# A change to a kernel

A Trainium2 kernel in raw Bass. Each change is traced through the code before it is run; then its result is given, and at the end why.

## The inputs

From the reference program:

~~~python
kernel_name = 'mk_seq_preln_d1_jaxref_r2_b5c8cb'
~~~

The reference program's inputs, by name, type and shape:

~~~text
L0_attn_x: float32 [4, 2048, 512]
L0_attn_conv_w: float32 [512, 1, 4]
L0_attn_conv_b: float32 [512]
L0_attn_Win: float32 [512, 80]
L0_attn_b_in: float32 [80]
L0_attn_Wout: float32 [16, 512]
L0_attn_b_out: float32 [512]
L0_attn_A_log: float32 [16]
L0_ffn_w_router: float32 [512, 64]
L0_ffn_b_router: float32 [64]
L0_ffn_we_gate: float32 [64, 512, 256]
L0_ffn_we_up: float32 [64, 512, 256]
L0_ffn_we_down: float32 [64, 256, 512]
L0_ffn_ws_gate: float32 [512, 256]
L0_ffn_ws_up: float32 [512, 256]
L0_ffn_ws_down: float32 [256, 512]
~~~

## The kernel

This version passes the check below. Parts that the changes do not touch are left out, as marked.

~~~python
from contextlib import ExitStack
import concourse.bass as bass
from concourse import mybir
ALU = mybir.AluOpType
ACT = mybir.ActivationFunctionType
AX = mybir.AxisListType
F32 = mybir.dt.float32
F32R = mybir.dt.float32r
BF16 = mybir.dt.bfloat16
I32 = mybir.dt.int32
U32 = mybir.dt.uint32
P = 128
B, L, D = 4, 2048, 512
T = B * L
DC = D // P
N_STATE, TAPS = 16, 4
PROJ = 3 * N_STATE
E, F, TOPK = 64, 256, 8
# ... lines 19 to 22 left out
LN_EPS = 1e-5
A_EPS = 1e-4
ROW = D + E
NB = T // P
TILES = T * TOPK // P + E
TABLE = (TILES // P + 1) * P
SUB = 4
# ... lines 30 to 35 stand in the diff
    if not isinstance(count, int) or count > 0:
        eng.wait_ge(sem, count)
def peeled(eng, n, body):
    body(0)
    with eng.Fori(1, n - 1) as i:
        body(i)
# ... lines 42 to 58 stand in the diff
        R = B * N_STATE
        block = ctx.enter_context(nc.Block())
        @block.gpsimd
        def _(pool):
            nc.gpsimd.memset(k.bias_raw[:], 0.0).then_inc(cleared, 1)
            nc.gpsimd.memset(k.ident[:], 0.0).then_inc(cleared, 1)
            nc.gpsimd.memset(k.tri[:], 1.0).then_inc(cleared, 1)
# ... lines 66 to 68 left out
            nc.gpsimd.iota(ahead_i[:], [[1, NB]], base=0, channel_multiplier=-1).then_inc(made, 1)
            nc.gpsimd.iota(left_i[:], [[0, P]], base=NB, channel_multiplier=-1).then_inc(made, 1)
            nc.gpsimd.iota(slot_i[:], [[1, P]], base=0, channel_multiplier=0).then_inc(made, 1)
            nc.gpsimd.iota(block_i[:], [[0, 1]], base=0, channel_multiplier=1).then_inc(made, 1)
            nc.gpsimd.iota(row_i[:], [[1, TABLE]], base=0, channel_multiplier=0).then_inc(made, 1)
            nc.gpsimd.iota(rank_i[:], [[P, TABLE]], base=0, channel_multiplier=1).then_inc(made, 1)
            nc.gpsimd.iota(k.tile_i[:], [[P, TILES // P + 1]], base=0, channel_multiplier=1).then_inc(made, 1)
            pool.wait_ge(cleared, 4)
            nc.gpsimd.affine_select(out=k.ident[:], in_=k.ident[:], compare_op=ALU.not_equal, fill=1.0,
                                    base=0, pattern=[[-1, P]], channel_multiplier=1).then_inc(made, 1)
            for tri in (k.tri, k.neg_tri):
                nc.gpsimd.affine_select(out=tri[:], in_=tri[:], compare_op=ALU.is_ge, fill=0.0,
                                        base=0, pattern=[[1, P]], channel_multiplier=-1).then_inc(made, 1)
        @block.vector
        def _(dve):
            nc.vector.memset(k.zeros[:], 0.0).then_inc(dve_made, 1)
# ... lines 85 to 92 stand in the diff
            nc.vector.tensor_copy(k.tile_f[:], k.tile_i[:])
            nc.vector.tensor_copy(block_f[:], block_i[:])
            dve.drain()
            nc.vector.tensor_scalar(k.last_weight[:, P - 1:P], k.rank_row[:, 0:1], 1.0, None, ALU.add)
            nc.vector.tensor_copy(k.ahead[:], ahead[:])
            nc.vector.tensor_scalar(k.is_ahead[:], ahead[:], 1.0, None, ALU.min)
            nc.vector.tensor_scalar(block_i[:], block_i[:], SUB - 1, None, ALU.bitwise_and)
            nc.vector.tensor_scalar(is_first[:], block_f[:], 0.0, float((SUB - 1) * L - P), ALU.is_equal, ALU.mult)
            dve.drain()
            nc.vector.tensor_copy(in_group[:], block_i[:])
            dve.drain()
            nc.vector.tensor_scalar(step[:], in_group[:], 0.0, float(P - SUB * L), ALU.is_equal, ALU.mult)
            dve.drain()
# ... lines 106 to 112 stand in the diff
            for b in range(B):
                for at in (0, R):
                    sp.dma_start(k.wout_raw[at + N_STATE * b:at + N_STATE * (b + 1), b, :], k.Wout).then_inc(k.wout_loaded, 16)
            sp.wait_ge(cleared, 1)
            for at in (R, R + 32):
                for b in range(B):
                    sp.dma_start(k.bias_raw[at:at + 1, b, :], k.b_out.unsqueeze(0)).then_inc(k.wout_loaded, 16)
            sp.dma_start(k.router_bias[:], k.b_router.partition_broadcast(P)).then_inc(k.wout_loaded, 16)
            sp.dma_start(k.rows[T:T + P, :], k.zeros[:]).then_inc(k.zeros_stored, 16)
            sp.dma_start(k.out[T:T + P, :], k.zeros[:, 0:D]).then_inc(k.zeros_stored, 16)
def ssm_inputs(nc, k):
    QT = 4
    QL = L // QT
    HB = 64
    with ExitStack() as ctx:
        def sb(name, shape, dt=F32):
            return ctx.enter_context(nc.sbuf_tensor(name, shape, dt))
        def ps(name, shape, dt=F32):
            return ctx.enter_context(nc.psum_tensor(name, shape, dt))
        def sem(name):
            return ctx.enter_context(nc.semaphore("a_" + name))
# ... lines 134 to 149 left out
        turned = [ps(f"a_turned{i}", [P, DC, P]) for i in range(4)]
        product = [ps(f"a_product{i}", [P, QL]) for i in range(2)]
        bias_ps = ps("a_bias_ps", [P, 1])
# ... lines 153 to 173 left out
        def _(sp):
# ... lines 175 to 178 left out
            for j in range(2):
                sp.dma_start(b_pair[0:N_STATE, j:j + 1], k.b_in[0:N_STATE].unsqueeze(1)).then_inc(w_loaded, 16)
# ... lines 181 to 237 left out
        def _(pe):
# ... lines 239 to 241 left out
            for c in range(DC):
                last = nc.tensor.matmul(bias_ps[0:PROJ, :], win48[:, c, :], conv_b[:, c:c + 1],
                                        start=(c == 0), stop=(c == DC - 1))
            last.then_inc(bias_summed, 1)
            def turn(b, q):
                for s in range(SUB):
# ... lines 248 to 250 left out
                    for c in range(DC):
                        last = nc.tensor.transpose(turned[s][:, c, :], xn[:, s, c * P:(c + 1) * P], k.ident[:])
                    last.then_inc(turned_done, 1)
            def project(b, q):
                pe.wait_ge(xnT_ready, NT * b + min(SUB * (q + 1) + 1, NT) + SUB)
                pe.wait_ge(proj_ready, QT * b + q + 1)
                for pair in range(2):
                    for c in range(DC):
                        at = QL * q + 2 * pair
                        last = nc.tensor.matmul(product[q % 2][:], wtap[:, pair, c, :], xnT[:, c, at:at + QL],
                                                start=(pair == 0 and c == 0), stop=(pair == 1 and c == DC - 1))
                last.then_inc(product_done, 1)
# ... lines 263 to 269 left out
        def _(act):
            for j, w in enumerate((k.ws_gate, k.ws_up)):
# ... lines 272 to 279 left out
            def keep_turned(b, q):
                act.wait_ge(product_done, QT * b + min(q + 2, QT))
                for s in range(SUB):
                    i = NT * b + SUB * q + s
                    act.wait_ge(turned_done, i + 1 + SUB)
                    at = 1 + P * (SUB * q + s)
                    nc.scalar.activation(xnT[:, :, at:at + P], turned[s][:], ACT.Identity).then_inc(xnT_ready, 1)
            def keep_product(b, q):
                act.wait_ge(product_done, QT * b + q + 1 + QT)
                if q == 0:
                    after(act, proj_stored, 96 * b)
                nc.scalar.activation(proj[:, QL * q:QL * (q + 1)], product[q % 2][:], ACT.Identity,
                                     bias=bias[:]).then_inc(proj_ready, 1)
            def batch(b):
# ... lines 294 to 301 left out
                for j in range(3):
                    for half in range(2):
                        at = HB * half + N_STATE * j
                        act.dma_start(k.proj[half, j, b], proj[at:at + N_STATE, half:L + half]).then_inc(proj_stored, 16)
            peeled(act, B, batch)
def scan_states(nc, k):
    R = B * N_STATE
    H = L // 2
    with ExitStack() as ctx:
        def sb(name, shape, dt=F32):
            return ctx.enter_context(nc.sbuf_tensor("s_" + name, shape, dt))
        def sem(name):
            return ctx.enter_context(nc.semaphore("s_" + name))
# ... lines 315 to 346 left out
        def _(sp):
            for at in range(0, P, N_STATE):
                sp.dma_start(a_log[at:at + N_STATE, :], k.A_log.unsqueeze(1)).then_inc(a_loaded, 16)
            def load(j, half, sem):
                rows = k.proj[half, j].rearrange("b n l -> (b n) l")
                for late in range(2):
                    sp.dma_start(part[R * late:R * late + R, j, half, :],
                                 rows[:, H * late:H * late + H]).then_inc(sem, 16)
# ... lines 355 to 402 left out
        def _(v):
# ... lines 404 to 461 left out
            for late in range(2):
                cols = slice(H * late, H * late + H)
# ... lines 464 to 466 left out
def token_tiles(nc, k):
    G = L // P
    with ExitStack() as ctx:
        def sb(name, shape, dt=F32):
            return ctx.enter_context(nc.sbuf_tensor("t_" + name, shape, dt))
        def ps(name, shape, dt=F32):
            return ctx.enter_context(nc.psum_tensor("t_" + name, shape, dt))
        def sem(name):
            return ctx.enter_context(nc.semaphore("t_" + name))
# ... lines 476 to 510 left out
        g_open = sb("g_open", [P, SUB, GROUPS])
        masked = sb("masked", [P, SUB, E])
        top = sb("top", [P, SUB, TOPK])
        struck = sb("struck", [P, SUB, E])
        chosen = sb("chosen", [P, 2, SUB, E], BF16)
        picked = sb("picked", [P, SUB, E])
        partial = sb("partial", [P, SUB, E // 2])
# ... lines 518 to 524 stand in the diff
        ps_h = ps("ps_h", [P, FC, P])
        ps_gu = [ps(f"ps_gu{i}", [P, 2, F]) for i in range(2)]
        ps_o = ps("ps_o", [P, D])
        ps_count = ps("ps_count", [E, SUB, P])
        first_y = (ps_y[:], ps_o[:], ps_gu[0][:].rearrange("p j f -> p (j f)"), ps_gu[1][:].rearrange("p j f -> p (j f)"))
        x_loaded = [sem(f"x_loaded{i}") for i in range(SUB)]
        chs_ready = sem("chs_ready")
# ... lines 532 to 559 left out
        ranks_loaded = sem("ranks_loaded")
        block = ctx.enter_context(nc.Block())
        rows = k.rows[0:T, :].rearrange("(b j p) d -> b j p d", j=G, p=P)
        out = k.out[0:T, :].rearrange("(b j p) d -> b j p d", j=G, p=P)
        def walk(eng, step):
            def pair(n, first, last):
                for half in range(2):
                    g = 2 * n + half
                    behind = half if first else 2
                    ahead = 1 - half if last else 2
                    for s in range(SUB):
                        step(g, half, s, behind, ahead)
# ... lines 572 to 577 left out
        def _(sp):
# ... lines 579 to 581 left out
            def store_xn(g, half, s):
                sp.wait_ge(normed, SUB * g + s + 1)
                sp.dma_start(rows[s, g, :, 0:D], xn[:, half, s, :]).then_inc(xn_stored[half], 16)
            def store_weights(g):
                sp.wait_ge(weights_ready, g + 1)
                for s in range(SUB):
                    sp.dma_start(rows[s, g, :, D:ROW], weights[:, s, :]).then_inc(weights_stored, 16)
            def store_counts(g, half):
                sp.wait_ge(counts_kept, g + 1)
# ... lines 591 to 597 stand in the diff
            def step(g, half, s, behind, ahead):
                if ahead >= 2:
                    load_x(g + 2, s)
                if ahead >= 1 and s >= 2:
                    for t in (2 * s - 4, 2 * s - 3):
                        store_xn(g + 1, 1 - half, t)
                if s >= 2:
# ... lines 605 to 616 left out
            walk(sp, step)
# ... lines 618 to 622 left out
            for half, g in enumerate((G - 2, G - 1)):
                store_counts(g, half)
            for half in range(2):
                sp.wait_ge(counts_stored[half], 16 * G // 2)
            load_ranks(SUB * (G - 2), NB)
            for g in (G - 2, G - 1):
                store_weights(g)
            for s in range(SUB):
                sp.wait_ge(out_stored[s], 16 * G)
# ... lines 632 to 638 stand in the diff
                pool.wait_ge(var_ready, g + 1)
                after(pool, normed, SUB * g)
                nc.gpsimd.tensor_tensor(rstd[:], var_eps[:], k.nhalf[:], ALU.pow).then_inc(rstd_ready, 1)
            def weigh(g, half):
                pool.wait_ge(chosen_ready, g + 1)
                after(pool, weights_ready, g)
                nc.gpsimd.tensor_tensor(picked[:], scores[:, half], chosen[:, half], ALU.mult)
# ... lines 646 to 658 left out
                after(pool, weights_stored, 16 * SUB * g)
                nc.gpsimd.tensor_tensor(weights[:], picked[:], total[:].unsqueeze(2).to_broadcast([P, SUB, E]),
                                        ALU.mult).then_inc(weights_ready, 1)
            def step(g, half, s, behind, ahead):
                if s == 1 and ahead >= 1:
# ... lines 664 to 669 left out
            walk(pool, step)
            weigh(G - 1, 1)
        @block.tensor
        def _(pe):
# ... lines 674 to 689 left out
            def turn_x(g, half, s):
# ... lines 691 to 694 left out
                for c in range(DC):
                    last = nc.tensor.transpose(ps_x[:, c, :], chunks[:, c, :], k.ident[:])
                last.then_inc(xt_done, 1)
            def gate_up(g, s, turned):
# ... lines 699 to 701 left out
                for j, (x, w) in enumerate(((xT_high, k.w_gu_high), (xT_high, k.w_gu_low), (xT_low, k.w_gu_high))):
# ... lines 703 to 706 left out
                    for c in range(DC):
                        last = nc.tensor.matmul(ps_gu[s % 2][:], x[:, s % 2, c, :], w[:, :, c, :],
                                                start=(j == 0 and c == 0), stop=(j == 2 and c == DC - 1))
                last.then_inc(gu_done, 1)
            def route(g, s):
# ... lines 712 to 714 left out
                for c in range(DC):
                    last = nc.tensor.matmul(ps_r[:, s, :], xT[:, s % 2, c, :],
                                            k.w_r[:, c, :], start=(c == 0), stop=(c == DC - 1))
                last.then_inc(r_done, 1)
            def down(g, s):
# ... lines 720 to 722 left out
                for j, (x, w) in enumerate(((hT_high, k.w_down_high), (hT_high, k.w_down_low), (hT_low, k.w_down_high))):
                    if x is hT_low:
                        pe.wait_ge(hT_low_ready, i + 2)
                    for c in range(FC):
                        last = nc.tensor.matmul(ps_o[:], x[:, s % 2, c, :], w[:, c, :],
                                                start=(j == 0 and c == 0), stop=(j == 2 and c == FC - 1))
                last.then_inc(o_done, 1)
            def turn_h(g, s):
# ... lines 731 to 734 left out
                for c in range(FC):
                    last = nc.tensor.transpose(ps_h[:, c, :], chunks[:, c, :], k.ident[:])
                last.then_inc(ht_done, 1)
            def count(g, half):
                pe.wait_ge(chosen_ready, g + 1)
                after(pe, counts_kept, g)
                for s in range(SUB):
# ... lines 742 to 747 left out
                    last = nc.tensor.matmul(ps_count[:, s, :], chosen[:, half, s, :], k.tri[:], start=True,
                                            stop=previous is None)
                    if previous is not None:
                        last = nc.tensor.matmul(ps_count[:, s, :], previous, k.neg_tri[:], start=False, stop=True)
                last.then_inc(counted, 1)
            def step(g, half, s, behind, ahead):
                if s < 2 and ahead >= 1:
# ... lines 755 to 757 left out
                elif ahead >= 1:
# ... lines 759 to 763 left out
                if s < 2 and ahead >= 1:
# ... lines 765 to 782 left out
            walk(pe, step)
# ... lines 784 to 787 left out
        def _(act):
# ... lines 789 to 792 left out
            def copy_states(g, half):
                after(act, y_done, SUB * (g - 1))
                nc.scalar.copy(chs[:, half], k.states[:, :, bass.ds(P * g, P)].bitcast(F32)).then_inc(chs_ready, 1)
            def normalize(g, half, s):
                if s == 0:
                    act.wait_ge(shift_ready, g + 1)
                    after(act, xn_stored[half], 8 * SUB * (g - half))
# ... lines 800 to 813 left out
            def score(g, half, s):
                i = SUB * g + s
                act.wait_ge(r_done, i + 1)
                if s == 0:
                    after(act, weights_ready, g - 1)
# ... lines 819 to 824 left out
            def keep_counts(g, half):
                act.wait_ge(counted, g + 1)
                after(act, counts_stored[half], 8 * (g - half))
                nc.scalar.copy(counts[:, half], ps_count[:]).then_inc(counts_kept, 1)
            def step(g, half, s, behind, ahead):
                if s == 1 and behind >= 2:
                    keep_counts(g - 2, half)
                if s == 1 and ahead >= 2:
                    copy_states(g + 2, half)
                if s >= 2 and ahead >= 1:
# ... lines 835 to 838 left out
                elif ahead >= 1:
# ... lines 840 to 847 left out
                elif ahead >= 1:
# ... lines 849 to 857 left out
            walk(act, step)
# ... lines 859 to 862 left out
        def _(v):
# ... lines 864 to 908 left out
            def finish(g, half, s):
                i = SUB * g + s
                v.wait_ge(o_done, i + 3)
                after(v, out_stored[s], 16 * g)
                nc.vector.tensor_tensor(y_out[:, s, :], x1[:, half, s, :], ps_o[:], ALU.add).then_inc(out_made, 1)
            def group_scores(g, half):
                v.wait_ge(scored, SUB * (g + 1) + SUB)
                nc.vector.tensor_tensor(biased[:], scores[:, half], k.router_bias[:].unsqueeze(1).to_broadcast(
# ... lines 917 to 936 left out
            def open_groups():
# ... lines 938 to 941 left out
                fourth = gsorted[:, :, TOP_GROUPS - 1:TOP_GROUPS].to_broadcast([P, SUB, GROUPS])
# ... lines 943 to 951 left out
                nc.vector.scalar_tensor_tensor(out=g_tied[:], in0=g_rank[:], scalar=float(TOP_GROUPS), in1=g_tied[:],
# ... lines 953 to 955 left out
            def choose(g, half):
                v.drain()
                nc.vector.tensor_tensor(
                    masked[:].rearrange("p s (g e) -> p (s g) e", e=GSIZE),
                    biased[:].rearrange("p s (g e) -> p (s g) e", e=GSIZE),
                    g_open[:].rearrange("p s g -> p (s g)").unsqueeze(2).to_broadcast([P, SUB * GROUPS, GSIZE]),
# ... lines 962 to 969 left out
                after(v, counted, g)
                after(v, weights_ready, g - 1)
                nc.vector.tensor_tensor(chosen[:, half], struck[:], masked[:], ALU.not_equal).then_inc(chosen_ready, 1)
            def step(g, half, s, behind, ahead):
                if s < 2 and ahead >= 1:
# ... lines 975 to 981 left out
                if s < 2 and ahead >= 1:
                    residual(g + 1, 1 - half, 2 * s + 1)
                    spread(g + 1, 1 - half, (2 * s, 2 * s + 1))
                if s == 1 and ahead >= 1:
                    variance()
                if s == 2 and ahead >= 1:
# ... lines 988 to 990 left out
                elif ahead >= 1:
# ... lines 992 to 1010 left out
            walk(v, step)
# ... lines 1012 to 1017 left out
def tile_table(nc, k):
    Q = TILES // P + 1
    with ExitStack() as ctx:
        def sb(name, shape, dt=F32):
            return ctx.enter_context(nc.sbuf_tensor("q_" + name, shape, dt))
        ones = sb("ones", [P, E])
        begun_i = sb("begun_i", [P, E], I32)
        tiles = sb("tiles", [P, E])
        used = sb("used", [P, E])
        upto = sb("upto", [P, E])
        last = sb("last", [P, 1])
        this = sb("this", [P, Q])
        before = sb("before", [P, Q])
# ... lines 1031 to 1033 left out
        first = sb("first", [P, Q])
        order_i = sb("order_i", [P, Q], I32)
        place_i = sb("place_i", [P, Q], I32)
# ... lines 1037 to 1041 left out
        order_of = sb("order_of", [P, E])
        two_before = sb("two_before", [P, Q])
        freed = sb("freed", [P, Q])
        reused = sb("reused", [P, Q])
        table = sb("table", [P, Q, 3], I32)
        ends = sb("ends", [E, 1])
        begins = sb("begins", [E, 1])
# ... lines 1049 to 1066 stand in the diff
        begins_made = ctx.enter_context(nc.semaphore("q_begins_made"))
        spread_out = ctx.enter_context(nc.semaphore("q_spread_out"))
        block = ctx.enter_context(nc.Block())
        @block.vector
        def _(v):
            nc.vector.memset(ones[:], 1.0)
            v.wait_ge(totalled, 1)
            nc.vector.tensor_scalar(begun_i[:], ps_total[:], float(P - 1), None, ALU.add)
# ... lines 1075 to 1083 left out
            nc.vector.tensor_scalar(last[:], upto[:, E - 1:E], -1.0, None, ALU.add)
            nc.vector.tensor_scalar(before[:], k.tile_f[:], -1.0, None, ALU.add)
            v.drain()
            nc.vector.tensor_scalar(this[:], k.tile_f[:], last[:], None, ALU.min)
            nc.vector.tensor_scalar(before[:], before[:], last[:], None, ALU.min)
            nc.vector.tensor_scalar(alive[:], k.tile_f[:], last[:], None, ALU.is_le)
            nc.vector.tensor_scalar(this_row[:], k.tile_row[0:E, :], last[0:E, :], None, ALU.min)
            v.wait_ge(upto_turned, 1)
            nc.vector.tensor_copy(ends[:], ps_turned[:, 0, 0:1])
            v.drain()
            nc.vector.tensor_tensor(begins[:], ends[:], ps_turned[:, 1, 0:1], ALU.subtract)
            v.drain()
            nc.vector.tensor_scalar(of_tile[:], this_row[:], begins[:], None, ALU.is_ge)
            nc.vector.tensor_scalar(begins[:], begins[:], float(P), None, ALU.mult)
            v.drain()
            nc.vector.scalar_tensor_tensor(out=of_tile[:], in0=this_row[:], scalar=ends[:], in1=of_tile[:],
# ... lines 1100 to 1106 stand in the diff
                for j, (tile, what, of) in enumerate(((this, expert, ones), (this, order, used),
                                                      (before, order_before, used), (this, first, tiles))):
                    nc.vector.scalar_tensor_tensor(out=scrap[:, 4 * q + j, :], in0=upto[:], scalar=tile[:, q:q + 1],
                                                   in1=of[:], op0=ALU.is_le, op1=ALU.mult, accum_out=what[:, q:q + 1])
            nc.vector.tensor_tensor(order_of[:], order_of[:], used[:], ALU.subtract)
            v.drain()
# ... lines 1113 to 1123 left out
            nc.vector.tensor_tensor(first[:], first[:], k.tile_f[:], ALU.subtract)
            nc.vector.tensor_scalar(place_i[:], order_i[:], WSLOTS - 1, None, ALU.bitwise_and)
            nc.vector.tensor_tensor(new[:], order_before[:], before[:], ALU.max)
            v.drain()
            nc.vector.tensor_tensor(first[:], first[:], alive[:], ALU.mult)
            nc.vector.tensor_copy(place[:], place_i[:])
            nc.vector.scalar_tensor_tensor(out=new[:], in0=expert[:], scalar=2.0, in1=new[:], op0=ALU.mult, op1=ALU.add)
            v.drain()
            nc.vector.scalar_tensor_tensor(out=table[:, :, 0], in0=new[:], scalar=float(WSLOTS), in1=place[:],
                                           op0=ALU.mult, op1=ALU.add)
            nc.vector.scalar_tensor_tensor(out=table[:, :, 1], in0=first[:], scalar=1.0, in1=k.tile_f[:],
                                           op0=ALU.add, op1=ALU.add)
            nc.vector.scalar_tensor_tensor(out=table[:, :, 2], in0=freed[:], scalar=1.0, in1=reused[:],
                                           op0=ALU.add, op1=ALU.add)
# ... lines 1138 to 1159 stand in the diff
        @block.sync
        def _(sp):
            sp.wait_ge(made, 1)
            sp.dma_start(k.table.rearrange("(q p) f -> p q f", p=P), table[:]).then_inc(stored, 16)
            sp.wait_ge(stored, 16)
            sp.dma_start(k.tiles[:], k.table.rearrange("t f -> (t f)").unsqueeze(0)).then_inc(stored, 16)
            sp.wait_ge(stored, 32)
def expert_tiles(nc, k):
# ... lines 1168 to 1171 left out
    with ExitStack() as ctx:
        def sb(name, shape, dt=F32):
            return ctx.enter_context(nc.sbuf_tensor("e_" + name, shape, dt))
        def ps(name, shape, dt=F32):
            return ctx.enter_context(nc.psum_tensor("e_" + name, shape, dt))
        def sem(name):
            return ctx.enter_context(nc.semaphore("e_" + name))
# ... lines 1179 to 1181 left out
        w_high = sb("w_high", [P, WSLOTS, W], F32R)
        w_low = sb("w_low", [P, WSLOTS, W], F32R)
        x_ids = sb("x_ids", [P, UNROLL], U32)
        y_ids = sb("y_ids", [P, UNROLL], U32)
        x = sb("x", [P, XS, ROW])
        weight = sb("weight", [P, SHORT])
        xT_high = sb("xT_high", [P, 2, DC, P], F32R)
        xT_low = sb("xT_low", [P, 2, DC, P], F32R)
        silu = sb("silu", [P, 2, F])
        h = sb("h", [P, 2, F])
# ... lines 1192 to 1198 stand in the diff
        tile_ids = sb("tile_ids", [P, TABLE])
        ps_x = ps("ps_x", [P, DC, P])
        ps_gu = [ps(f"ps_gu{i}", [P, 2, F]) for i in range(2)]
        ps_h = ps("ps_h", [P, FC, P])
        ps_find = [ps(f"ps_find{i}", [P, 2, P + 2]) for i in range(2)]
        ps_y = [ps(f"ps_y{i}", [P, D]) for i in range(2)]
        w_loaded = [sem(f"w_loaded{i}") for i in range(WS)]
# ... lines 1206 to 1217 left out
        PARTS = (slice(0, DOWN), slice(DOWN, W))
# ... lines 1219 to 1232 left out
        def walk(eng, step):
            for s in range(UNROLL):
                step(s, s)
            with eng.Fori(1, TILES // UNROLL - 1) as n:
                for s in range(UNROLL):
                    step(UNROLL * n + s, s)
            for s in range(UNROLL):
                step(TILES - UNROLL + s, s)
        def short_walk(eng, step):
            for i in range(UNROLL):
                step(i, i % SHORT, lambda ahead, i=i: (i + ahead) % UNROLL)
            with eng.Fori(UNROLL // SHORT, (TILES - UNROLL) // SHORT) as n:
                even = eng.snap((n & 1) * SHORT, min_val=0, max_val=SHORT)
                odd = eng.snap(SHORT - even, min_val=0, max_val=SHORT)
                for s in range(SHORT):
                    step(SHORT * n + s, s,
                         lambda ahead, s=s: ((even, odd)[(s + ahead) // SHORT % 2] + (s + ahead) % SHORT))
            for i in range(TILES - UNROLL, TILES):
                step(i, i % SHORT, lambda ahead, i=i: (i + ahead) % UNROLL)
        def exists(i):
            return not isinstance(i, int) or 0 <= i < TILES
        def entry(eng, i, field, most):
            return eng.value_load(k.tiles[0:1, bass.ds(3 * i + field, 1)], min_val=min(field, 1),
                                  max_val=most)
        class Words:
            def __init__(self, eng):
                self.eng, self.held = eng, [None] * UNROLL
            def load(self, i, s):
                if exists(i):
                    word = entry(self.eng, i, 0, 2 * WSLOTS * E - 1)
                    self.held[s % UNROLL] = [self.eng.snap(word & (WSLOTS - 1)), word]
            def place(self, s):
                return self.held[s][0]
            def is_new(self, s):
                return (self.held[s][1] & WSLOTS) > 0
            def expert(self, s):
                return self.held[s][1] // (2 * WSLOTS)
        def split_weights(eng, words, s, move):
            half = eng.snap(words.place(s) & 1)
# ... lines 1272 to 1274 left out
        def _(sp):
            words = Words(sp)
            def load_weights(i, s):
                words.load(i, s)
                e = sp.snap(words.expert(s), min_val=0, max_val=E - 1)
                half = sp.snap(words.place(s) & 1)
                after(sp, w_high_ready[0], i - WS + 1)
                sp.wait_ge(w_low_ready[1], entry(sp, i, 2, TILES + 2))
                sp.sem_inc(sp_begun, 1)
                for at, w in ((0, k.we_gate), (DC * F, k.we_up), (DOWN, k.we_down)):
                    sp.dma_start(w_raw[:, bass.ds(half, 1), at:at + DC * F],
                                 w[bass.ds(e, 1)].rearrange("o (p c) f -> p o (c f)", p=P),
# ... lines 1287 to 1290 left out
            def step(i, s):
# ... lines 1292 to 1298 left out
            walk(sp, step)
# ... lines 1300 to 1302 left out
        def _(pool):
            def gather(i, s):
                pool.wait_ge(ids_ready, i + 1)
                after(pool, xt_done, i - XS + 1)
                after(pool, weight_ready, i - XS + 1)
                pool.sem_inc(pool_begun, 1)
                pool.indirect_dma_start(x[:, s % XS, :], None, k.rows, bass.IndirectOffsetOnAxis(x_ids[:, s:s + 1], 0)) \
                    .then_inc(gathered[s % XS], 16)
            def add(i, s):
                first = entry(pool, i, 1, TILES)
                pool.wait_ge(y_made, i + 1)
                pool.wait_ge(retired, first)
                pool.sem_inc(pool_begun, 1)
                pool.indirect_dma_start(k.out, bass.IndirectOffsetOnAxis(y_ids[:, s:s + 1], 0), y[:, s % YS, :], None,
                                        compute_op=ALU.add).then_inc(added[s % YS], 16)
            def step(i, s):
# ... lines 1319 to 1324 left out
            walk(pool, step)
# ... lines 1326 to 1330 left out
        def _(pe):
            words = Words(pe)
            def turn_x(i, s):
                pe.wait_ge(gathered[s % XS], 16 // XS * (i - s % XS) + 16)
                after(pe, xT_low_ready, i)
                chunks = x[:, s % XS, 0:D].rearrange("p (q c) -> p c q", c=DC)
                for c in range(DC):
# ... lines 1338 to 1344 stand in the diff
                for t, e in enumerate(experts):
                    last = nc.tensor.matmul(ps_find[t // 2][:, t % 2, :], past[:, t, :],
                                            k.ranks[:, bass.ds(e, 1), :].rearrange("j o t -> j (o t)"), start=True,
                                            stop=True)
                    if t % 2 == 1:
                        last.then_inc(found, 2)
            def gate_up(i, s):
                place = words.place(s)
                high, low = (w[:, bass.ds(place, 1), 0:DOWN].rearrange("p o (j c f) -> p c (o j) f", j=2, c=DC)
# ... lines 1354 to 1356 left out
                after(pe, h_made, i - 1)
                n = 0
                for x, w in ((xT_high, high), (xT_high, low), (xT_low, high)):
                    if x is xT_low:
                        pe.wait_ge(xT_low_ready, i + 1)
                    for c in range(DC):
                        last = nc.tensor.matmul(ps_gu[s % 2][:], x[:, s % 2, c, :], w[:, c], start=(n == 0),
# ... lines 1364 to 1367 left out
                last.then_inc(gu_done, 1)
            def down(i, s):
                place = words.place(s)
                high, low = (w[:, bass.ds(place, 1), DOWN:W].rearrange("p o (c d) -> p c (o d)", c=FC)
# ... lines 1372 to 1374 left out
                after(pe, y_made, i - 1)
                n = 0
                for x, w in ((hT_high, high), (hT_high, low), (hT_low, high)):
                    if x is hT_low:
                        pe.wait_ge(hT_low_ready, i + 1)
                    for c in range(FC):
                        last = nc.tensor.matmul(ps_y[s % 2][:], x[:, s % 2, c, :], w[:, c], start=(n == 0),
                                                stop=(n == 3 * FC - 1))
                        n += 1
                last.then_inc(y_done, 1)
            def turn_h(i, s):
                pe.wait_ge(h_made, i + 1)
                after(pe, hT_low_ready, i)
                chunks = h[:, s % 2, :].rearrange("p (q c) -> p c q", c=FC)
                for c in range(FC):
                    last = nc.tensor.transpose(ps_h[:, c, :], chunks[:, c, :], k.ident[:])
                last.then_inc(ht_done, 1)
# ... lines 1392 to 1402 left out
            def step(i, s):
# ... lines 1404 to 1418 left out
            walk(pe, step)
# ... lines 1420 to 1423 left out
        def _(act):
            words = Words(act)
            def split_high(i, s, part):
                if part == 0:
                    act.wait_ge(w_loaded[s % WS], 48 // WS * (i - s % WS) + 48)
                    after(act, gu_done, i - WSLOTS + 1)
                else:
                    after(act, y_done, i - WSLOTS + 1)
                act.sem_inc(act_begun, 1)
                split_weights(act, words, s, lambda half, place: nc.scalar.copy(
                    w_high[:, bass.ds(place, 1), PARTS[part]], w_raw[:, bass.ds(half, 1), PARTS[part]]))
                act.drain().then_inc(w_high_ready[part], 1)
            def keep_x(i, s, slot):
                e = act.snap(words.expert(s), min_val=0, max_val=E - 1)
                act.wait_ge(xt_done, i + 1)
                after(act, gu_done, i - 1)
                nc.scalar.copy(xT_high[:, s % 2], ps_x[:]).then_inc(xT_high_ready, 1)
                after(act, retired, i - YS + 2)
                nc.scalar.copy(y_ids[:, bass.ds(slot, 1)], tile_ids[:, bass.ds(i, 1)])
                after(act, y_made, i - SHORT + 1)
                nc.scalar.copy(weight[:, s % SHORT:s % SHORT + 1],
                               x[:, bass.ds(slot, 1), bass.ds(e + D, 1)].rearrange("p o d -> p (o d)")) \
                    .then_inc(weight_ready, 1)
            def activate(i, s):
                act.wait_ge(gu_done, i + 1)
                after(act, h_made, i - 1)
                nc.scalar.activation(silu[:, s % 2, :], ps_gu[s % 2][:, 0, :], ACT.Silu).then_inc(silu_ready, 1)
            def keep_h(i, s):
                act.wait_ge(ht_done, i + 1)
                after(act, y_done, i - 1)
                nc.scalar.copy(hT_high[:, s % 2], ps_h[:]).then_inc(hT_high_ready, 1)
            def take_ids(i, column):
                act.wait_ge(picked, i + 1)
                nc.scalar.copy(x_ids[:, bass.ds(column, 1)], tile_ids[:, bass.ds(i, 1)]).then_inc(ids_ready, 1)
            def step(i, s, slot):
# ... lines 1459 to 1479 left out
            short_walk(act, step)
            keep_h(TILES - 1, SHORT - 1)
        @block.vector
        def _(v):
            words = Words(v)
            def split_low(i, s, part):
                v.wait_ge(w_high_ready[part], i + 1)
                v.sem_inc(dve_begun, 1)
                split_weights(v, words, s, lambda half, place: nc.vector.tensor_tensor(
                    w_low[:, bass.ds(place, 1), PARTS[part]], w_raw[:, bass.ds(half, 1), PARTS[part]],
                    w_high[:, bass.ds(place, 1), PARTS[part]].bitcast(F32), ALU.subtract))
                v.drain().then_inc(w_low_ready[part], 1)
            def keep_low(i, s):
                v.wait_ge(xT_high_ready, i + 1)
                after(v, gu_done, i - 1)
                nc.vector.tensor_tensor(xT_low[:, s % 2], ps_x[:], xT_high[:, s % 2].bitcast(F32),
                                        ALU.subtract).then_inc(xT_low_ready, 1)
            def keep_h_low(i, s):
                v.wait_ge(hT_high_ready, i + 1)
                after(v, y_done, i - 1)
                nc.vector.tensor_tensor(hT_low[:, s % 2], ps_h[:], hT_high[:, s % 2].bitcast(F32),
                                        ALU.subtract).then_inc(hT_low_ready, 1)
            def hidden(i, s):
                v.wait_ge(silu_ready, i + 1)
                after(v, ht_done, i - 1)
                nc.vector.tensor_tensor(h[:, s % 2, :], silu[:, s % 2, :], ps_gu[s % 2][:, 1, :],
                                        ALU.mult).then_inc(h_made, 1)
            def scale(i, s, slot):
                v.wait_ge(y_done, i + 1)
                v.wait_ge(weight_ready, i + 1)
                after(v, retired, i - YS + 2)
# ... lines 1511 to 1518 stand in the diff
                nc.vector.tensor_tensor(rest[:, t:t + 2], k.rank[:, bass.ds(i + t, 2)], ps_find[t // 2][:, :, P],
                                        ALU.subtract)
                v.drain()
                for u in range(2):
                    nc.vector.scalar_tensor_tensor(out=below[:, u], in0=ps_find[t // 2][:, u, 0:P],
                                                   scalar=rest[:, t + u:t + u + 1], in1=k.last_weight[:],
# ... lines 1525 to 1527 left out
                nc.vector.tensor_tensor(tile_ids[:, bass.ds(i + t, 2)], tokens[:, t:t + 2], ps_find[t // 2][:, :, P + 1],
                                        ALU.add).then_inc(picked, 2)
            def step(i, s, slot):
# ... lines 1531 to 1557 left out
            short_walk(v, step)
# ... lines 1559 to 1561 left out
def program(nc, x, conv_w, conv_b, Win, b_in, Wout, b_out, A_log, w_router, b_router,
            we_gate, we_up, we_down, ws_gate, ws_up, ws_down, out):
    with ExitStack() as ctx:
        def sb(name, shape, dt=F32):
            return ctx.enter_context(nc.sbuf_tensor(name, shape, dt))
# ... lines 1567 to 1576 left out
        k.b_router = b_router
        k.we_gate = we_gate
        k.we_up = we_up
        k.we_down = we_down
        k.ws_gate = ws_gate
        k.ws_up = ws_up
        k.ws_down = ws_down
# ... lines 1584 to 1596 stand in the diff
            def sb(name, shape, dt=F32):
# ... lines 1598 to 1606 stand in the diff
            k.tile_f = sb("tile_f", [P, TILES // P + 1])
            k.tile_row = sb("tile_row", [P, TABLE])
            k.rank_row = sb("rank_row", [P, TABLE])
            k.router_bias = sb("router_bias", [P, E])
            k.wout_high = sb("wout_high", [P, B, D], F32R)
            k.wout_low = sb("wout_low", [P, B, D], F32R)
            k.states = sb("states", [P, 2, L], F32R)
# ... lines 1614 to 1618 left out
            k.wout_loaded = early.enter_context(nc.semaphore("wout_loaded"))
            k.shared_loaded = early.enter_context(nc.semaphore("shared_loaded"))
            k.zeros_stored = early.enter_context(nc.semaphore("zeros_stored"))
            with ExitStack() as raw:
                k.zeros, k.wout_raw, k.bias_raw, k.w_gu, k.w_down = (
                    raw.enter_context(nc.sbuf_tensor(name, shape, F32)) for name, shape in
# ... lines 1625 to 1635 left out
def kernel(**inputs):
# ... lines 1637 to 1641 left out
    for name in _INS:
        a = np.ascontiguousarray(inputs[name])
        arrays["in_" + name] = a
        args.append(nc.dram_tensor("in_" + name, a.shape, mybir.dt.from_np(a.dtype), kind="ExternalInput").ap())
    args.append(nc.dram_tensor("out_0", (T + P, D), F32, kind="ExternalOutput").ap())
# ... lines 1647 to 1649 left out
~~~

## The check

Each version is built for the chip and then run in the instruction-level simulator with its race detector on. The run must end, and the outputs must be finite and agree with the reference within bounds. A version can fail by a data race, a semaphore race, a deadlock, NaN or inf, wrong values, a read of memory that it has not written, or a refusal by the build. The simulator fills memory that was never written with NaN and refuses most reads of bytes that still belong to an earlier tile. The race detector takes semaphore waits and drains, with what follows from them, as order. Queue order serves between TensorE's matmuls and transposes, except in the row-tile case below; on another engine it does not order a compute instruction's write after an earlier compute instruction's read, whatever the distance. It also counts as data races, when nothing orders them, two engines on one PSUM bank and 32-partition quadrant, reads included; two matmuls from different row tiles of one tiling mode into one bank and quadrant; and two Pool instructions in which different Q7 cores both read or both write the same 16 partitions, the cores being counted from each operand's start partition. A wait on an engine's compute instruction covers its earlier compute instructions. Most reads of SBUF or PSUM bytes last written under another tensor's name are refused, padding included.

## Change 1, to the kernel above

~~~diff
--- before.py
+++ after.py
@@ -30,6 +30,7 @@
 WSLOTS = 4
 UNROLL, SHORT = 8, 4
 NEG = -3.0e38
+FAR = float(1 << 20)
 class Shared:
     pass
 def after(eng, sem, count):
@@ -42,17 +43,17 @@
     body(n - 1)
 def constants(nc, k):
     with ExitStack() as ctx:
-        ahead_i = ctx.enter_context(nc.sbuf_tensor("ahead_i", [NB, NB], I32))
-        ahead = ctx.enter_context(nc.sbuf_tensor("ahead", [NB, NB], F32))
-        left_i = ctx.enter_context(nc.sbuf_tensor("left_i", [NB, P], I32))
+        ahead_i = ctx.enter_context(nc.sbuf_tensor("ahead_i", [P, NB], I32))
+        ahead = ctx.enter_context(nc.sbuf_tensor("ahead_f", [P, NB], F32))
+        left_i = ctx.enter_context(nc.sbuf_tensor("left_i", [P, P], I32))
         row_i = ctx.enter_context(nc.sbuf_tensor("row_i", [P, TABLE], I32))
         rank_i = ctx.enter_context(nc.sbuf_tensor("rank_i", [P, TABLE], I32))
-        slot_i = ctx.enter_context(nc.sbuf_tensor("slot_i", [NB, P], I32))
-        block_i = ctx.enter_context(nc.sbuf_tensor("block_i", [NB, 1], I32))
-        block_f = ctx.enter_context(nc.sbuf_tensor("block_f", [NB, 1], F32))
-        in_group = ctx.enter_context(nc.sbuf_tensor("in_group", [NB, 1], F32))
-        is_first = ctx.enter_context(nc.sbuf_tensor("is_first", [NB, 1], F32))
-        step = ctx.enter_context(nc.sbuf_tensor("step", [NB, 1], F32))
+        slot_i = ctx.enter_context(nc.sbuf_tensor("slot_i", [P, P], I32))
+        block_i = ctx.enter_context(nc.sbuf_tensor("block_i", [P, 1], I32))
+        block_f = ctx.enter_context(nc.sbuf_tensor("block_f", [P, 1], F32))
+        in_group = ctx.enter_context(nc.sbuf_tensor("in_group", [P, 1], F32))
+        is_first = ctx.enter_context(nc.sbuf_tensor("is_first", [P, 1], F32))
+        step = ctx.enter_context(nc.sbuf_tensor("step", [P, 1], F32))
         made = ctx.enter_context(nc.semaphore("consts_made"))
         cleared = ctx.enter_context(nc.semaphore("consts_cleared"))
         dve_made = ctx.enter_context(nc.semaphore("consts_dve_made"))
@@ -85,8 +86,15 @@
             nc.vector.memset(k.wout_raw[:], 0.0).then_inc(dve_made, 1)
             nc.vector.memset(k.last_weight[:], 1.0)
             dve.wait_ge(made, 7)
-            nc.vector.tensor_scalar(ahead[:], ahead_i[:], 0.0, None, ALU.max)
-            nc.vector.tensor_copy(k.left[:], left_i[:])
+            for rows, first in ((slice(0, NB), 0.0), (slice(NB, P), float(NB))):
+                nc.vector.tensor_scalar(ahead[rows], ahead_i[rows], first, 0.0, ALU.add, ALU.max)
+            nc.vector.tensor_scalar(block_i[:], block_i[:], NB - 1, None, ALU.bitwise_and)
+            for half in range(2):
+                for other in range(2):
+                    nc.vector.memset(k.not_half[E // 2 * half:E // 2 * half + E // 2, other, :], FAR * (half != other))
+            dve.drain()
+            for rows, first in ((slice(0, NB), 0.0), (slice(NB, P), float(NB))):
+                nc.vector.tensor_scalar(k.left[rows], left_i[rows], first, None, ALU.add)
             nc.vector.tensor_copy(k.slot_row[:], slot_i[:])
             nc.vector.tensor_copy(k.tile_row[:], row_i[:])
             nc.vector.tensor_copy(k.rank_row[:], rank_i[:])
@@ -106,7 +114,7 @@
             nc.vector.scalar_tensor_tensor(out=step[:], in0=step[:], scalar=float(L), in1=is_first[:], op0=ALU.add,
                                            op1=ALU.add)
             dve.drain()
-            nc.vector.tensor_copy(k.ranks[:, :, P + 1], step[:].to_broadcast([NB, E]))
+            nc.vector.tensor_copy(k.ranks[:, :, P + 1], step[:].to_broadcast([P, E // 2]))
         @block.sync
         def _(sp):
             sp.wait_ge(dve_made, 2)
@@ -518,7 +526,7 @@
         total = sb("total", [P, SUB])
         inverse = sb("inverse", [P, SUB])
         weights = sb("weights", [P, SUB, E])
-        counts = sb("counts", [E, 2, SUB, P], BF16)
+        counts = sb("counts", [E, 2, SUB, P])
         ps_y = ps("ps_y", [P, D])
         ps_x = ps("ps_x", [P, DC, P])
         ps_r = ps("ps_r", [P, SUB, E])
@@ -591,7 +599,9 @@
                 sp.dma_start(k.counts[bass.ds(SUB * g, SUB)].rearrange("s e t -> e s t"), counts[:, half]) \
                     .then_inc(counts_stored[half], 16)
             def load_ranks(at, to):
-                sp.dma_start(k.ranks[at:to, :, 0:P], k.counts[at:to]).then_inc(ranks_loaded, 16)
+                for half in range(2):
+                    sp.dma_start(k.ranks[NB * half + at:NB * half + to, :, 0:P].bitcast(F32),
+                                 k.counts[at:to, E // 2 * half:E // 2 * half + E // 2]).then_inc(ranks_loaded, 16)
             def store_out(g, s):
                 sp.wait_ge(out_made, SUB * g + s + 2)
                 sp.dma_start(out[s, g], y_out[:, s, :]).then_inc(out_stored[s], 16)
@@ -632,7 +642,7 @@
             for half in range(2):
                 sp.wait_ge(xn_stored[half], 16 * SUB * G // 2)
             sp.wait_ge(weights_stored, 16 * SUB * G)
-            sp.wait_ge(ranks_loaded, 32)
+            sp.wait_ge(ranks_loaded, 64)
         @block.gpsimd
         def _(pool):
             def deviation(g):
@@ -1049,18 +1059,19 @@
         begins_row = sb("begins_row", [E, P])
         this_row = sb("this_row", [E, TABLE])
         of_tile = sb("of_tile", [E, TABLE])
-        base = sb("base", [E, NB])
+        base = sb("base", [E, 2, NB])
         def ps(name, shape):
             return ctx.enter_context(nc.psum_tensor("q_" + name, shape, F32))
         ps_total = ps("ps_total", [P, E])
         ps_base = ps("ps_base", [E, NB])
-        ps_step = ps("ps_step", [NB, E])
+        ps_step = ps("ps_step", [P, E // 2])
         ps_turned = ps("ps_turned", [E, 2, P])
-        ps_begin = [ps(f"ps_begin{i}", [NB, 512]) for i in range(2)]
+        ps_begin = [ps(f"ps_begin{i}", [P, 512]) for i in range(2)]
         ps_first = [ps(f"ps_first{i}", [P, 512]) for i in range(2)]
         made = ctx.enter_context(nc.semaphore("q_made"))
         stored = ctx.enter_context(nc.semaphore("q_stored"))
         totalled = ctx.enter_context(nc.semaphore("q_totalled"))
+        half_totalled = ctx.enter_context(nc.semaphore("q_half_totalled"))
         upto_made = ctx.enter_context(nc.semaphore("q_upto_made"))
         upto_turned = ctx.enter_context(nc.semaphore("q_upto_turned"))
         of_tile_made = ctx.enter_context(nc.semaphore("q_of_tile_made"))
@@ -1100,7 +1111,9 @@
                                            op0=ALU.is_lt, op1=ALU.mult).then_inc(of_tile_made, 1)
             nc.vector.tensor_copy(begins_row[:], begins[:].to_broadcast([E, P])).then_inc(begins_made, 1)
             v.wait_ge(totalled, 3)
-            nc.vector.tensor_scalar(base[:], ps_base[:], begins[:], None, ALU.add).then_inc(begins_made, 1)
+            nc.vector.scalar_tensor_tensor(out=base[:], in0=ps_base[:].unsqueeze(1).to_broadcast([E, 2, NB]),
+                                           scalar=begins[:], in1=k.not_half[:], op0=ALU.add,
+                                           op1=ALU.add).then_inc(begins_made, 1)
             nc.vector.tensor_copy(k.ranks[:, :, P], ps_step[:])
             v.drain()
             for q in range(Q):
@@ -1138,22 +1151,30 @@
             v.drain().then_inc(made, 1)
             for i, (at, to) in enumerate(((0, 512), (512, TABLE))):
                 v.wait_ge(spread_out, 2 * i + 2)
-                nc.vector.scalar_tensor_tensor(out=k.begin[:, at:to], in0=k.tile_row[0:NB, at:to], scalar=float(-P),
+                nc.vector.scalar_tensor_tensor(out=k.begin[:, at:to], in0=k.tile_row[:, at:to], scalar=float(-P),
                                                in1=ps_begin[i][:, 0:to - at], op0=ALU.mult, op1=ALU.add)
                 nc.vector.tensor_tensor(k.rank[:, at:to], k.rank_row[:, at:to], ps_first[i][:, 0:to - at], ALU.subtract)
         @block.tensor
         def _(pe):
-            totals = k.ranks[:, :, P - 1]
-            nc.tensor.matmul(ps_total[:], k.left[:], totals, start=True, stop=True).then_inc(totalled, 1)
-            nc.tensor.matmul(ps_base[:], totals, k.ahead[:], start=True, stop=True).then_inc(totalled, 1)
-            nc.tensor.matmul(ps_step[:], k.is_ahead[:], totals, start=True, stop=True).then_inc(totalled, 1)
+            totals = k.ranks[:, :, P - 1].bitcast(F32)
+            halves = [(slice(NB * half, NB * half + NB), slice(E // 2 * half, E // 2 * half + E // 2)) for half in range(2)]
+            for half, (blocks, experts) in enumerate(halves):
+                after(pe, half_totalled, half)
+                nc.tensor.matmul(ps_total[:, experts], k.left[blocks], totals[blocks], start=True,
+                                 stop=True).then_inc((half_totalled, totalled)[half], 1)
+            for blocks, experts in halves:
+                last = nc.tensor.matmul(ps_base[experts], totals[blocks], k.ahead[blocks], start=True, stop=True)
+            last.then_inc(totalled, 1)
+            for blocks, experts in halves:
+                last = nc.tensor.matmul(ps_step[blocks], k.is_ahead[blocks], totals[blocks], start=True, stop=True)
+            last.then_inc(totalled, 1)
             pe.wait_ge(upto_made, 1)
             nc.tensor.transpose(ps_turned[:, 0, :], upto[:], k.ident[:])
             nc.tensor.transpose(ps_turned[:, 1, :], tiles[:], k.ident[:]).then_inc(upto_turned, 1)
             pe.wait_ge(of_tile_made, 1)
             pe.wait_ge(begins_made, 2)
             for i, (at, to) in enumerate(((0, 512), (512, TABLE))):
-                nc.tensor.matmul(ps_begin[i][:, 0:to - at], base[:], of_tile[:, at:to], start=True,
+                nc.tensor.matmul(ps_begin[i][:, 0:to - at], base[:].rearrange("e h j -> e (h j)"), of_tile[:, at:to], start=True,
                                  stop=True).then_inc(spread_out, 1)
                 nc.tensor.matmul(ps_first[i][:, 0:to - at], begins_row[:], of_tile[:, at:to], start=True,
                                  stop=True).then_inc(spread_out, 1)
@@ -1192,7 +1213,7 @@
         hT_high = sb("hT_high", [P, 2, FC, P], F32R)
         hT_low = sb("hT_low", [P, 2, FC, P], F32R)
         y = sb("y", [P, YS, D])
-        past = sb("past", [NB, SHORT, P], BF16)
+        past = sb("past", [P, SHORT, P], F32R)
         rest = sb("rest", [P, SHORT])
         below = sb("below", [P, 2, P])
         tokens = sb("tokens", [P, SHORT])
@@ -1338,7 +1359,7 @@
                     last = nc.tensor.transpose(ps_x[:, c, :], chunks[:, c, :], k.ident[:])
                 last.then_inc(xt_done, 1)
             def expert_of(i):
-                return pe.snap(entry(pe, i, 0, 2 * WSLOTS * E - 1) // (2 * WSLOTS), min_val=0, max_val=E - 1)
+                return pe.snap(entry(pe, i, 0, 2 * WSLOTS * E - 1) // (2 * WSLOTS) & (E // 2 - 1), min_val=0, max_val=E // 2 - 1)
             def find(i, experts):
                 pe.wait_ge(marked, i + SHORT)
                 after(pe, picked, i)
@@ -1511,8 +1532,8 @@
                 nc.vector.tensor_scalar(y[:, bass.ds(slot, 1), :].rearrange("p o d -> p (o d)"), ps_y[s % 2][:],
                                         weight[:, s % SHORT:s % SHORT + 1], None, ALU.mult).then_inc(y_made, 1)
             def mark(i):
-                nc.vector.tensor_tensor(past[:], k.slot_row[:].unsqueeze(1).to_broadcast([NB, SHORT, P]),
-                                        k.begin[:, bass.ds(i, SHORT)].unsqueeze(2).to_broadcast([NB, SHORT, P]),
+                nc.vector.tensor_tensor(past[:], k.slot_row[:].unsqueeze(1).to_broadcast([P, SHORT, P]),
+                                        k.begin[:, bass.ds(i, SHORT)].unsqueeze(2).to_broadcast([P, SHORT, P]),
                                         ALU.is_ge).then_inc(marked, SHORT)
             def pick(i, t):
                 v.wait_ge(found, i + t + 2)
@@ -1584,13 +1605,13 @@
         k.out = out
         k.proj = nc.dram_tensor("ssm_proj", [2, PROJ // N_STATE, B, N_STATE, L], F32).ap()
         k.rows = nc.dram_tensor("token_rows", [T + P, ROW], F32).ap()
-        k.counts = nc.dram_tensor("rank_counts", [NB, E, P], BF16).ap()
+        k.counts = nc.dram_tensor("rank_counts", [NB, E, P], F32).ap()
         k.table = nc.dram_tensor("tile_table", [(TILES // P + 1) * P, 3], I32).ap()
         k.ident = sb("ident", [P, P])
-        k.slot_row = sb("slot_row", [NB, P])
+        k.slot_row = sb("slot_row", [P, P])
         k.last_weight = sb("last_weight", [P, P])
-        k.ranks = sb("ranks", [NB, E, P + 2], BF16)
-        k.begin = sb("begin", [NB, TABLE])
+        k.ranks = sb("ranks", [P, E // 2, P + 2], F32R)
+        k.begin = sb("begin", [P, TABLE])
         k.rank = sb("rank", [P, TABLE])
         k.tiles = sb("tiles", [1, TABLE * 3], I32)
         with ExitStack() as early:
@@ -1598,9 +1619,10 @@
                 return early.enter_context(nc.sbuf_tensor(name, shape, dt))
             k.tri = sb("tri", [P, P], BF16)
             k.neg_tri = sb("neg_tri", [P, P], BF16)
-            k.ahead = sb("ahead_bf", [NB, NB], BF16)
-            k.is_ahead = sb("is_ahead", [NB, NB], BF16)
-            k.left = sb("left", [NB, P], BF16)
+            k.ahead = sb("ahead", [P, NB])
+            k.is_ahead = sb("is_ahead", [P, NB])
+            k.left = sb("left", [P, P])
+            k.not_half = sb("not_half", [E, 2, NB])
             k.nhalf = sb("nhalf", [P, SUB])
             k.euler = sb("euler", [P, 1])
             k.tile_i = sb("tile_i", [P, TILES // P + 1], I32)
~~~

### Trace

1. The diff, hunk by hunk (T = 8192, NB = 64, E = 64, TILES = 576, TABLE = 640).
- New constant `FAR` = 2^20.
- `constants` scratch tensors grow from 64 to 128 partitions; `ahead` is renamed `ahead_f`.
- Vector constants: `ahead` and `k.left` written per half; `block_i` masked in place; four memsets of new `k.not_half`; one drain.
- `k.ranks[:, :, P + 1]` copy now [128, 32].
- `counts` SBUF becomes F32.
- `load_ranks`: two DMAs per call, destination `k.ranks` viewed as F32.
- `ranks_loaded` wait 32 → 64.
- `base` [64, 2, 64]; `ps_step` [128, 32]; `ps_begin` [128, 512]; semaphore `half_totalled`.
- `base` made by `scalar_tensor_tensor` with `k.not_half`.
- `k.begin` from all 128 rows.
- PE: three matmuls become six half matmuls on `totals` viewed as F32; `base` rearranged as lhsT.
- `past` [128, 4, 128] F32R.
- `expert_of` masked with 31.
- `mark` on 128 partitions.
- `k.counts` F32; `slot_row`, `begin` on 128 partitions; `k.ranks` [128, 32, 130] F32R.
- `ahead`, `is_ahead`, `left` F32 on 128 partitions; `not_half` allocated.

2. Space. `k.ranks` goes from 64·130·2 = 16640 to 32·130·4 = 16640 bytes per partition, unchanged. `past` grows 1 KiB, `counts` 2 KiB, `not_half` 512 B, `base` 256 B. More partitions cost nothing per row. The total cannot be formed. The PSUM tensors of `tile_table` remain eight, each within one bank: `ps_step` 128 B, `ps_begin` 2048 B.

3. Constant values. `ahead_i[p, j] = j − p`; rows 64..127 add 64 and give max(j − (p − 64), 0). `left_i = 64 − p`; plus 64 gives 64 − (p − 64). Row 64: left = 64, as row 0; row 127: left = 1, as row 63. `block_i & 63` makes `block_f` repeat 0..63, so `step` repeats per half.

4. Vector order in `constants`. Is the in-place write of `block_i` ordered? `dve.wait_ge(made, 7)` precedes it; the seven iotas are issued before the three `affine_select`s, and a wait on an engine's compute instruction covers its earlier compute instructions, so the iota of `block_i` is done. Its next reader, `tensor_copy(block_f[:], block_i[:])`, follows the new `dve.drain()`. The second mask of `block_i` follows the existing drain. `k.ahead` reads `ahead` two drains later. The memsets of `not_half` cover partitions 0..31 and 32..63, other = 0 and 1: four disjoint regions, all 64 × 2 × 64 elements, values 0, FAR, FAR, 0. Nothing in this block overlaps without a drain.

5. `load_ranks`. One printed call, `load_ranks(56, 64)`; the earlier call is left out, and the old constant 32 means two calls. Now 2 × 2 × 16 = 64, matching the wait, which asks for the full count and so cannot be met early. The last call writes partitions 56..63 (experts 0..31) and 120..127 (experts 32..63); shapes [8, 32, 128] on both sides. The Trainium skill page "DMA: Bandwidth & Descriptors" states that a float32r destination always casts and that casting is GpSimd-only; the `.bitcast(F32)` makes both sides F32, so the SP DMA is a plain copy. The store of `counts[:, half]` is F32 to F32 as well.

6. Is `k.ranks` legal as an F32R matmul operand? `find` reads it as F32R with `past` as F32R: both operands share a dtype, K = 128, M = 128, N = 130, even. Columns 0..127 arrive by DMA under an F32 view, columns 128 and 129 by Vector copies. The Trainium skill does not say whether the build demands an F32R-typed producer. The values are integers of magnitude up to a few thousand: counts at most 128, `step` 2048, −3968 or similar multiples of 128, `ps_step` at most 8192. Per-block increments and 0/1 masks were exact in BF16 or near it before; wider storage loses nothing. All bytes are written under the name `ranks`: 128 partitions × 32 × 130.

7. `ps_total`, two row tiles. Half 0 uses rows 0..63 and writes columns 0..31 on all 128 partitions; half 1 uses rows 64..127 and writes columns 32..63 of the same bank and quadrants. That is the cross-row-tile case. `after(pe, half_totalled, half)`: half 0 skips (count 0), its matmul increments `half_totalled`; half 1 waits `half_totalled >= 1`. The wait closes it. The second `start=True` clears the written-bits of the bank; the Trainium skill page "PSUM — Partial Sum Buffer" states that only bits are cleared, not data, and nothing accumulates here. Half 1 increments `totalled` to 1, which releases the Vector read of all 64 columns.

8. `ps_base`. Half 0: lhsT `totals[0:64]` [64, 32], rhs `k.ahead[0:64]` [64, 64], output partitions 0..31, quadrant 0, tile (0, 0). Half 1: rows 64..127, output partitions 32..63, quadrant 1, tile (64, 32). Different row tiles, same bank, different quadrants; the check counts only bank and quadrant together. Tile starts 0, 32, 64 are legal positions.

9. `ps_step`. Half 0 writes partitions 0..63 (quadrants 0, 1), half 1 partitions 64..127 (quadrants 2, 3), shape [64, 32] each: disjoint. `totalled` reaches 2 after the `ps_base` pair and 3 after the `ps_step` pair. The Trainium skill page "TensorE: Matmul & The Clock Gate" states that matmuls end in program order, so the increment on the last one covers the first. `v.wait_ge(totalled, 3)` precedes both Vector reads. Each group has its own bank, so no cross-group collision arises.

10. `base`. in0 is PSUM broadcast to [64, 2, 64], one PSUM input only; `begins` and `not_half` start at partition 0. `not_half` is allocated among `ahead` and `left`, which `tile_table` already reads; its writer is in an earlier block. `begins_made` still reaches 2. As lhsT, `base` is [64, 128] contiguous, `of_tile` [64, 512] then [64, 128]; output [128, 512].

11. Values in `find`. For tile t of expert 40, `of_tile[:, t]` selects row 40: `not_half[40, 0]` = FAR, `[40, 1]` = 0. `begin[0:64, t]` = base + 2^20 − 128·t, at least 2^20 − 81792, far above slot 127, so `past` is 0 there. Rows 64..127 hold the old values, and `40 & 31` = 8 selects `ranks[64:128, 8]`, loaded from expert 32 + 8. For expert 5 the halves swap. Sums stay below 2^24, exact in F32. `//` binds tighter than `&`, so the mask applies to the expert. For tiles clamped by `this_row`, one expert is still selected, as before.

12. Forecast. Counts agree, values reproduce the old table, and every new byte has a writer. The riskiest new access is the second `ps_total` matmul from row tile 64 into the bank of the first, closed by `after(pe, half_totalled, half)`. The remaining doubt is the build's treatment of F32R data written through an F32 view, which the printed lines do not decide. The version is expected to pass.

Verdict before the run: it passes the check (chance of passing: 66 in 100).

### Result

The version passed the check. It also gave the right result on a Trainium2 chip.

## Why change 1 passed

A near version failed with a data race:

~~~text
PsumBankConflict: PSUM bank conflict (core 0): PE WRITE(q_ps_total) and the earlier PE WRITE(q_ps_total) both use PSUM bank 0, partitions 0-31, and nothing orders them: the earlier instruction is PE instruction #2436 and engine PE is only synchronized with PE instructions through #2435. PSUM collision: two Tensor Engine matmuls from different row tiles (stationary operands at SBUF partitions 0 and 64, tiling mode 64x128) write the same PSUM bank quadrant (partitions 0-127 and 0-127) without ordering. The PE array runs different row tiles of one tiling mode concurrently; on trn2 this is NRT error 1004 (PSUM_COLLISION) at 4 or more fp32 columns per matmul and silently wrong sums at 1-2 columns [cut]
~~~

From that version to this one:

~~~diff
--- before.py
+++ after.py
@@ -1072,4 +1072,5 @@
         stored = ctx.enter_context(nc.semaphore("q_stored"))
         totalled = ctx.enter_context(nc.semaphore("q_totalled"))
+        half_totalled = ctx.enter_context(nc.semaphore("q_half_totalled"))
         upto_made = ctx.enter_context(nc.semaphore("q_upto_made"))
         upto_turned = ctx.enter_context(nc.semaphore("q_upto_turned"))
@@ -1158,7 +1159,8 @@
             totals = k.ranks[:, :, P - 1].bitcast(F32)
             halves = [(slice(NB * half, NB * half + NB), slice(E // 2 * half, E // 2 * half + E // 2)) for half in range(2)]
-            for blocks, experts in halves:
-                last = nc.tensor.matmul(ps_total[:, experts], k.left[blocks], totals[blocks], start=True, stop=True)
-            last.then_inc(totalled, 1)
+            for half, (blocks, experts) in enumerate(halves):
+                after(pe, half_totalled, half)
+                nc.tensor.matmul(ps_total[:, experts], k.left[blocks], totals[blocks], start=True,
+                                 stop=True).then_inc((half_totalled, totalled)[half], 1)
             for blocks, experts in halves:
                 last = nc.tensor.matmul(ps_base[experts], totals[blocks], k.ahead[blocks], start=True, stop=True)
~~~

The riskiest place is `ps_total`. The change splits one matmul into two with 64 rows each: `k.left[0:64]` writes columns 0..31 and `k.left[64:128]` writes columns 32..63. Both cover all 128 partitions of one bank.

The rule comes from the message and from the Trainium skill page "PSUM — Partial Sum Buffer", which agree here: matmuls from different row tiles of one tiling mode run concurrently and must not write one bank and quadrant together, even at disjoint columns. Program order does not separate them.

The near version issued the pair back to back, with only `last.then_inc(totalled, 1)` behind it. Its message names both writes of `q_ps_total`, stationary operands at partitions 0 and 64, and PE synchronized only through #2435 while the earlier write is #2436. At 32 columns per matmul, the message puts this in the range of error 1004; no chip run of that version is shown.

Here the first matmul increments `half_totalled` on completion, and `after(pe, half_totalled, half)` makes the second wait for 1.

The `ps_base` and `ps_step` pairs keep no such wait. Their outputs protect them: partitions 0..31 against 32..63, and 0..63 against 64..127, disjoint quadrants. The vendor guide quoted on that page words the row-tile ban per bank, wider than the message; the correct chip result shows no harm in that run.

The trace in hindsight. Step 7 decided it: it named the cross-row-tile writes to `ps_total` and the wait that orders them.

Step 6 is false in "`step` 2048, −3968": the values are 2048, −6016 (128 − 8192 + 2048), and 0 where `block_f` is 0 (−6016 + 6016). The verdict does not depend on it.

Step 5 inferred the unprinted first `load_ranks` call from the old constant 32. Step 6 bounded `counts` and `ps_step` without the left-out lines of `count`.

The result settles the open doubt: the build accepts `k.ranks` filled through `.bitcast(F32)` and read as F32R, and the chip run gave the right result.

To carry over. When a matmul is split into halves whose operands start at different partitions, list the PSUM bank and quadrants that each half writes. Where two row tiles of one tiling mode share a bank and quadrant, even at disjoint columns, check that a wait or an explicit drain orders the second matmul after the first.
